# A change to a kernel

A Trainium2 kernel in raw Bass. Each change is traced through the code before it is run; then its result is given, and at the end why.

## The inputs

From the reference program:

~~~python
kernel_name = 'mk_vit_tower_cls_d1_tok_img1024_r4_01a92c'
~~~

The reference program's inputs, by name, type and shape:

~~~text
x: float32 [16, 96, 96, 3]
cls_tok: float32 [1, 1, 256]
L0_tok_W_proj: float32 [256, 768]
L0_tok_b_proj: float32 [256]
L0_tok_pos_emb: float32 [36, 256]
L0_attn_Wq: float32 [256, 256]
L0_attn_Wk: float32 [256, 256]
L0_attn_Wv: float32 [256, 256]
L0_attn_Wo: float32 [256, 256]
L0_attn_bo: float32 [256]
L0_attn_betas: float32 [1, 4, 1, 1]
L0_attn_mem: float32 [4, 64, 64]
L0_attn_z: float32 [4, 64, 1]
L0_ffn_ln_gamma: float32 [256]
L0_ffn_ln_beta: float32 [256]
L0_ffn_router_w: float32 [8, 256]
L0_ffn_w12: float32 [8, 2048, 256]
L0_ffn_w3: float32 [8, 256, 1024]
~~~

## The kernel

This version passes the check below. Parts that the changes do not touch are left out, as marked.

~~~python
from contextlib import ExitStack
import numpy as np
import concourse.bass as bass
from concourse import mybir
F32 = mybir.dt.float32
F32R = mybir.dt.float32r
BF16 = mybir.dt.bfloat16
U32 = mybir.dt.uint32
ALU = mybir.AluOpType
ACT = mybir.ActivationFunctionType
AX_X = mybir.AxisListType.X
P = 128
D = 256
KD = D // P
IMAGES, SIDE, PATCH, CHANNELS = 16, 96, 16, 3
NPATCH = (SIDE // PATCH) ** 2
S = NPATCH + 1
T = IMAGES * S
KE = PATCH * PATCH * CHANNELS // P
IMG_PER_GROUP = P // S
G_ROWS = IMG_PER_GROUP * S
GROUPS = -(-T // G_ROWS)
ROWS = [min(G_ROWS, T - g * G_ROWS) for g in range(GROUPS)]
HEADS, HD = 4, 64
HALF = GROUPS // 2 * G_ROWS + 1
EXPERTS, TOPK = 8, 2
F = 1024
FC = F // P
CAP = -(-T * TOPK * 5 // (4 * EXPERTS))
NS = CAP
TILE_SLOTS = (P, NS - P)
LANES = (P, 48)
ROW = 288
TOP_AT, TOPI_AT, TOKEN_AT = D, D + 8, D + 16
AREA = 640
SCATTER_ROWS = (P, 64)
PIECE = 2 * KD * P
STEPS = EXPERTS * FC
EPS = 1e-5
FAR = 4096.0
MASKED = -3.0e38
def vit_tower(nc, xT, wpT, pos_cls, bias_rows, wqkvoT, bo, betas, mem_diag, z4, gamma, beta, routerT, w12T, w3T,
              c_mask, c_before, c_ident, c_token, c_head, c_expert, c_area, out):
    with ExitStack() as ctx:
        def sb(name, shape, dt=F32):
            return ctx.enter_context(nc.sbuf_tensor(name, shape, dt))
        def sem(name):
            return ctx.enter_context(nc.semaphore(name))
        bank = [ctx.enter_context(nc.psum_tensor(f"bank{i}", [P, 512], F32)) for i in range(8)]
        rows_dram = nc.dram_tensor("token_rows", (EXPERTS * AREA, ROW), F32, kind="Internal").ap()
# ... lines 51 to 64 left out
        gamma_t = sb("gamma_t", [P, KD])
# ... lines 66 to 69 left out
        unused = sb("unused", [1, 8])
        w12 = [sb(f"w12_{b}", [P, FC * PIECE]) for b in range(2)]
        w3 = [sb(f"w3_{b}", [P, FC, D]) for b in range(2)]
        dense = ExitStack()
        def sb1(name, shape, dt=F32):
            return dense.enter_context(nc.sbuf_tensor(name, shape, dt))
# ... lines 76 to 80 left out
        before = sb1("before", [G_ROWS, G_ROWS])
        x_flat = sb1("x_flat", [P, GROUPS * KE * G_ROWS])
        x_sb = x_flat[:, :].rearrange("p (g k c) -> p g k c", g=GROUPS, k=KE)
        x_taken = [0]
        def in_x_space(rows, a, b, c):
            start = x_taken[0]
            x_taken[0] += a * b * c
            return x_flat[0:rows, start:start + a * b * c].rearrange("p (a b c) -> p a b c", a=a, b=b)
# ... lines 89 to 91 left out
        area_row = sb1("area_row", [1, EXPERTS])
# ... lines 93 to 102 left out
        TP = GROUPS * G_ROWS
        WP, XG = KE * D, KE * G_ROWS
# ... lines 105 to 133 left out
        rstd2 = sb1("rstd2", [G_ROWS, GROUPS])
        minus_half = sb1("minus_half", [G_ROWS, 1])
        dense.close()
        w12.append(sb("w12_2", [P, FC * PIECE]))
        xb = [sb(f"xb{b}", [P, KD, NS]) for b in range(2)]
        sg = sb("sg", [P, 2, NS])
        hid = sb("hid", [P, 4, NS])
        yT = sb("yT", [P, KD, NS])
        w_slot = sb("w_slot", [P, EXPERTS, 2])
        slot_token = sb("slot_token", [P, EXPERTS, 2], U32)
        yw = [[sb(f"yw{b}_{s}", [P, D]) for s in range(2)] for b in range(2)]
        in_wp = [sem(f"in_wp{n}") for n in range(2)]
        in_x = [sem(f"in_x{g}") for g in range(GROUPS)]
# ... lines 147 to 220 left out
        w3_in = [sem(f"w3_in{b}") for b in range(2)]
        xT_in_psum = sem("xT_in_psum")
        xb_done = sem("xb_done")
        slots_done = sem("slots_done")
        gate_up_in_psum = sem("gate_up_in_psum")
        silu_done = sem("silu_done")
        hid_done = sem("hid_done")
        down_done = sem("down_done")
        last_half = sem("last_half")
        last_yT_done = sem("last_yT_done")
        yT_done = sem("yT_done")
        y_in_psum = sem("y_in_psum")
        yw_done = [sem(f"yw_done{s}") for s in range(2)]
        scattered = [[sem(f"scattered{b}_{s}") for s in range(2)] for b in range(2)]
        def cols(g):
            return slice(g * G_ROWS, g * G_ROWS + ROWS[g])
        WIDE = [(m, n) for n in range(2) for m in range(2)]
        QK_BANK = (6, 7, 0, 1)
        WP_HALVES = (slice(0, KE // 2), slice(KE // 2, KE))
        def half(n):
            return (slice(0, HALF), slice(HALF, T))[n]
        WIDTH = (HALF, T - HALF)
        MEM_HALF = (slice(0, HALF - 2), slice(HALF - 2, T))
        DEN_HALF = (slice(0, GROUPS // 2 * G_ROWS), slice(GROUPS // 2 * G_ROWS, T))
        HALF_GROUPS = (range(0, GROUPS // 2), range(GROUPS // 2, GROUPS))
        S_BANK = ((2, 3), (0, 1))
        PT_BANK = 4
        PV_BANK, WO_BANK = 5, 6
        ROUTER_BANKS = (7, 7, 7, 3, 2, 0)
        block = ctx.enter_context(nc.Block())
        @block.sync
        def _(sp):
# ... lines 253 to 269 left out
            sp.dma_start(head_rows[:, :, :], c_head).then_inc(in_attn, 16)
            sp.dma_start(gamma_t[:, :], gamma).then_inc(in_ffn, 16)
            sp.dma_start(beta_t[:, :], beta).then_inc(in_ffn, 16)
            sp.dma_start(router_sb[:, :, :], routerT).then_inc(in_ffn, 16)
            sp.dma_start(before[:, :], c_before).then_inc(in_ffn, 16)
            sp.dma_start(expert_iota[:, :], c_expert.partition_broadcast(G_ROWS)).then_inc(in_ffn, 16)
            sp.dma_start(expert_of[:, :], c_expert.partition_broadcast(P)).then_inc(in_ffn, 16)
            sp.dma_start(area_row[:, :], c_area).then_inc(in_ffn, 16)
            sp.dma_start(token_info[:, :], c_token).then_inc(in_ffn, 16)
            sp.wait_ge(rows_cleared, 1)
# ... lines 280 to 283 left out
            for b in range(2):
                sp.dma_start(w12[b][:, :], w12T[b]).then_inc(w12_in[b], 16)
                sp.dma_start(w3[b][:, :, :], w3T[b]).then_inc(w3_in[b], 16)
            for g in range(GROUPS):
                sp.wait_ge(h2_done, g + 1)
# ... lines 289 to 294 left out
                    s, at = lo // P, lo % P
                    sp.dma_start(rows_in[at:at + hi - lo, e, s, :], rows_dram[e * AREA + lo:e * AREA + hi, :]).then_inc(rows_back[e], 16)
            for e in range(2, EXPERTS):
                if e >= 3:
                    sp.wait_ge(gate_up_in_psum, FC * (e - 2))
                sp.dma_start(w12[e % 3][:, :], w12T[e]).then_inc(w12_in[e % 3], 16)
                sp.wait_ge(down_done, FC * (e - 1))
                sp.dma_start(w3[e % 2][:, :, :], w3T[e]).then_inc(w3_in[e % 2], 16)
            for b in range(2):
                for s in range(2):
                    sp.wait_ge(scattered[b][s], 16 * EXPERTS // 2)
            sp.wait_ge(h2_stored, 16 * GROUPS)
        @block.tensor
        def _(pe):
            E_BANK, T_BANK, V_BANK = (0, 1), (2, 3), (4, 5)
            def embed(g):
                R = ROWS[g]
# ... lines 312 to 316 left out
                for k in range(KE):
# ... lines 318 to 322 left out
                    mm = pe.matmul(o, x_lo[g % 2][:, k, :], wp_hi[:, k, :], start=False, stop=(k == KE - 1))
                mm.then_inc(embed_done, 1)
            def turn_hn(g):
                R = ROWS[g]
                if g == 0:
                    pe.wait_ge(in_ident, 16)
                pe.wait_ge(hn_done, g + 1)
                if g >= 2:
                    pe.wait_ge(hnT_lo_done, g - 1)
                for k in range(KD):
                    tr = pe.transpose(bank[T_BANK[g % 2]][:, k * P:k * P + R], hn[0:R, g, k * P:(k + 1) * P], ident[0:R, 0:R])
                tr.then_inc(hnT_in_psum, 1)
            def value(g):
# ... lines 336 to 344 left out
                for k in range(KD):
                    pe.matmul(o, hnT_hi[:, k, full], w_hi[:, 2, k, :], start=(k == 0), stop=False)
                    pe.matmul(o, hnT_hi[:, k, full], w_lo[:, 2, k, :], start=False, stop=False)
                    mm = pe.matmul(o, hnT_lo[:, k, full], w_hi[:, 2, k, :], start=False, stop=(k == KD - 1))
                mm.then_inc(v_in_psum, 1)
            def keep_warm(passes):
                pe.wait_ge(in_wp[0], 16)
                for n in range(passes):
                    pe.matmul(bank[7][:, :], wp_sb[:, 0, 0:P], wp_sb[:, 0:2, :].rearrange("p k d -> p (k d)"), start=True, stop=True)
            def project_in(which, n):
                m, hf = WIDE[n]
                o, rows = bank[QK_BANK[n]][:, 0:WIDTH[hf]], slice(m * P, (m + 1) * P)
                if which == 1:
                    pe.wait_ge(q_done, n + 1)
                for k in range(KD):
                    pe.matmul(o, w_hi[:, which, k, rows], hnT_hi[:, k, half(hf)], start=(k == 0), stop=False)
                    pe.matmul(o, w_hi[:, which, k, rows], hnT_lo[:, k, half(hf)], start=False, stop=False)
                    mm = pe.matmul(o, w_lo[:, which, k, rows], hnT_hi[:, k, half(hf)], start=False, stop=(k == KD - 1))
                mm.then_inc(qk_in_psum, 1)
# ... lines 364 to 381 left out
            def memory_den(hf):
                pe.wait_ge(v_done, GROUPS)
                pe.wait_ge(sq_done, 2 * hf + 2)
                if hf == 1:
                    pe.wait_ge(den_read, 1)
                for g in HALF_GROUPS[hf]:
                    for m in range(2):
                        mm = pe.matmul(bank[PT_BANK][0:ROWS[g], g * HEADS:(g + 1) * HEADS], sqT[:, m, cols(g)], z_sb[:, m, :],
                                       start=(m == 0), stop=(m == 1))
                mm.then_inc(den_in_psum, 1)
            def turn_den(hf):
                pe.wait_ge(den_done, hf + 1)
                for n, g in enumerate(HALF_GROUPS[hf]):
                    R = ROWS[g]
                    tr = pe.transpose(bank[(PV_BANK, PT_BANK)[hf]][0:2 * HEADS, n * G_ROWS:n * G_ROWS + R],
                                      den_split[0:R, g, :, :].bitcast(F32).rearrange("p s h -> p (s h)"), ident[0:R, 0:R])
                tr.then_inc(denT_in_psum, 1)
            def memory(n):
                m, hf = WIDE[n]
                tokens = MEM_HALF[hf]
                W = tokens.stop - tokens.start
# ... lines 403 to 412 left out
            def score(g):
                R = ROWS[g]
# ... lines 415 to 425 left out
            def turn_probs(g):
                R = ROWS[g]
                pe.wait_ge(pn_done, g + 1)
                if g == 0:
                    pe.wait_ge(denT_done, 2)
                if g >= 1:
                    pe.wait_ge(pT_done, g)
                for hd in range(HEADS):
                    tr = pe.transpose(bank[PT_BANK][0:R, hd * R:(hd + 1) * R], probs[0:R, g % 2, hd, 0:R], ident[0:R, 0:R])
                tr.then_inc(pT_in_psum, 1)
            def attend(g):
                R = ROWS[g]
                pe.wait_ge(pT_done, g + 1)
                if g == 0:
                    pe.wait_ge(memgate_done, 4)
                if g >= 1:
                    pe.wait_ge(ao_done, g)
                for hd in range(HEADS):
                    rows = slice(HD * (hd % 2), HD * (hd % 2) + HD)
                    mm = pe.matmul(bank[PV_BANK][rows, (hd // 2) * R:(hd // 2 + 1) * R],
                                   v_sb[0:R, g, hd * HD:(hd + 1) * HD], probsT[0:R, g % 2, hd, 0:R], start=True, stop=True)
                mm.then_inc(pv_done, 1)
            def pass_time(o, passes):
                for n in range(passes):
                    pe.matmul(o, wp_sb[:, 0, 0:P], wp_sb[:, 0, :][:, 0:o.shape[-1]], start=True, stop=True)
            def project(g):
                R = ROWS[g]
# ... lines 453 to 464 left out
            def turn_xn(g):
                R = ROWS[g]
# ... lines 467 to 477 left out
            def route(g):
                R = ROWS[g]
                if g <= 2:
                    pe.wait_ge(exp_done, GROUPS - 1)
                    pass_time(bank[3][:, 0:240], 1)
                pe.wait_ge(xnT_done, g + 1)
                for k in range(KD):
                    mm = pe.matmul(bank[ROUTER_BANKS[g]][0:R, 2 * P:2 * P + EXPERTS], xnT[:, g % 2, k, 0:R],
                                   router_sb[:, k, :], start=(k == 0), stop=(k == KD - 1))
                mm.then_inc(logits_in_psum, 1)
            def count(g):
                R = ROWS[g]
                o = bank[ROUTER_BANKS[g]][0:R, 2 * P + EXPERTS:2 * P + 2 * EXPERTS]
                pe.wait_ge(logits_read, g + 1)
                pe.matmul(o, ones_bf[0:1, 0:R], area_bf[:, :], start=True, stop=False)
                for past in range(g):
                    pe.matmul(o, ones_bf[:, 0:R], hot[:, past, :], start=False, stop=False)
                pe.wait_ge(hot_done, g + 1)
                pe.matmul(o, before_bf[0:R, 0:R], hot[0:R, g, :], start=False, stop=True).then_inc(count_done, 1)
# ... lines 497 to 522 left out
            GU_BANK, YT_BANK, XB_BANK, Y_BANK = (0, 1, 2, 7), (3, 4), 5, 6
            def turn_x(e):
                pe.wait_ge(rows_back[e], 48)
                if e >= 1:
                    pe.wait_ge(xb_done, KD * e)
                for k in range(KD):
                    x_bank = bank[Y_BANK if e == 0 and k == 1 else XB_BANK]
                    for s, n in enumerate(TILE_SLOTS):
                        tr = pe.transpose(x_bank[:, k * D + s * P:k * D + s * P + n], rows_in[0:n, e, s, k * P:(k + 1) * P],
                                          ident[0:n, 0:n])
                    if e == 0 and k == 0:
                        tr.then_inc(xT_in_psum, 1)
                tr.then_inc(xT_in_psum, 1)
            def gate_up(e, fc):
                step, b = FC * e + fc, e % 2
                if fc == 0:
                    pe.wait_ge(w12_in[e % 3], 16 * (e // 3) + 16)
                    pe.wait_ge(xb_done, KD * (e + 1))
                if step >= len(GU_BANK):
                    pe.wait_ge(hid_done, step - len(GU_BANK) + 1)
                w = w12[e % 3][:, fc * PIECE:(fc + 1) * PIECE].rearrange("p (n k f) -> p n k f", n=2, k=KD)
                for part in range(2):
                    o = bank[GU_BANK[step % len(GU_BANK)]][:, part * NS:(part + 1) * NS]
                    for k in range(KD):
                        mm = pe.matmul(o, w[:, part, k, :], xb[b][:, k, :], start=(k == 0), stop=(k == KD - 1))
                mm.then_inc(gate_up_in_psum, 1)
            def down(e, fc):
                step = FC * e + fc
                pe.wait_ge(hid_done, step + 1)
                if fc == 0:
                    pe.wait_ge(w3_in[e % 2], 16 * (e // 2) + 16)
                    if e >= 1:
                        pe.wait_ge(yT_done, KD * e)
                for k in range(KD):
                    mm = pe.matmul(bank[YT_BANK[k]][:, 0:NS], w3[e % 2][:, fc, k * P:(k + 1) * P], hid[:, step % 4, :],
                                   start=(fc == 0), stop=(fc == FC - 1))
                    if step == STEPS - 1 and k == 0:
                        mm.then_inc(last_half, 1)
                mm.then_inc(down_done, 1)
            def turn_y(e):
                pe.wait_ge(yT_done, KD * (e + 1))
                if e >= 1:
                    pe.wait_ge(yw_done[1], e)
                for s, n in enumerate(TILE_SLOTS):
                    for k in range(KD):
                        tr = pe.transpose(bank[Y_BANK][0:n, s * D + k * P:s * D + (k + 1) * P], yT[:, k, s * P:s * P + n], ident[:, :])
                tr.then_inc(y_in_psum, 1)
            def turn_last_y():
                e = EXPERTS - 1
                pe.wait_ge(yT_done, KD * e + 1)
                pe.wait_ge(last_yT_done, 1)
                pe.wait_ge(yw_done[1], e)
                for s, n in enumerate(TILE_SLOTS):
                    for k in range(KD):
                        tr = pe.transpose(bank[(Y_BANK, XB_BANK)[s]][0:n, k * P:(k + 1) * P], yT[:, k, s * P:s * P + n], ident[:, :])
                    tr.then_inc(y_in_psum, 1)
            def keep_busy(passes):
                pe.wait_ge(w12_in[0], 16)
                pe.wait_ge(h2_done, GROUPS)
                for n in range(passes):
                    pe.matmul(bank[Y_BANK][:, :], w12[0][:, 0:P], w12[0][:, 0:512], start=True, stop=True)
            keep_busy(7)
            turn_x(0)
            for e in range(EXPERTS):
                for fc in range(FC):
                    gate_up(e, fc)
                    if fc >= 2:
                        down(e, fc - 2)
                    elif e >= 1:
                        down(e - 1, FC - 2 + fc)
                    if e >= 1 and fc == 2:
                        turn_y(e - 1)
                    if fc == 5 and e + 1 < EXPERTS:
                        turn_x(e + 1)
            down(EXPERTS - 1, FC - 2)
            down(EXPERTS - 1, FC - 1)
            turn_last_y()
        @block.scalar
        def _(act):
# ... lines 602 to 604 left out
            def copy_hnT(g):
                R = ROWS[g]
                act.wait_ge(hnT_in_psum, g + 1)
                if g == 0:
                    act.wait_ge(hnT_pad, 1)
                act.activation(hnT_hi[:, :, cols(g)], bank[2 + g % 2][:, 0:2 * P].rearrange("p (k c) -> p k c", k=KD)[:, :, 0:R],
                               ACT.Copy).then_inc(hnT_done, 1)
            def copy_v(g):
                R = ROWS[g]
                act.wait_ge(v_in_psum, g + 1)
                act.activation(v_sb[0:R, g, :], bank[4 + g % 2][0:R, 0:D], ACT.Copy).then_inc(v_done, 1)
            def split_x(g):
                act.wait_ge(in_x[g], 16)
                if g >= 2:
                    act.wait_ge(embed_done, g - 1)
                act.activation(x_hi[g % 2], x_sb[:, g, :, :], ACT.Copy).then_inc(x_hi_done, 1)
            def split_wp(n):
                act.wait_ge(in_wp[n], 16)
                act.activation(wp_hi[:, WP_HALVES[n], :], wp_sb[:, WP_HALVES[n], :], ACT.Copy).then_inc(wp_hi_done, 1)
            def split_w(which):
                act.wait_ge(in_w[0 if which == 2 else 1], 16)
                act.activation(w_hi[:, which, :, :], w_sb[:, which, :, :], ACT.Copy).then_inc(w_hi_done, 1)
            def copy_q(n):
                m, hf = WIDE[n]
                act.wait_ge(qk_in_psum, n + 1 + 2 * hf)
                act.activation(qT[:, m, half(hf)], bank[QK_BANK[n]][:, 0:WIDTH[hf]], ACT.Copy).then_inc(q_done, 1)
            def exp_q(n):
                m, hf = WIDE[n]
                act.wait_ge(qneg_done, n + 1)
                act.activation(qneg[:, m, half(hf)], qneg[:, m, half(hf)], ACT.Exp).then_inc(qexp_done, 1)
            def copy_k(n):
                m, hf = WIDE[n]
                act.wait_ge(qk_in_psum, n + 3 + 2 * hf)
                act.activation(kT[:, m, half(hf)], bank[QK_BANK[n]][:, 0:WIDTH[hf]], ACT.Copy).then_inc(k_done, 1)
            split_wp(0)
            split_x(0)
# ... lines 641 to 662 left out
            def turn_copy(hf):
                act.wait_ge(denT_in_psum, hf + 1)
                act.activation(denT[:, DEN_HALF[hf]], bank[(PV_BANK, PT_BANK)[hf]][0:2 * HEADS, 0:DEN_HALF[hf].stop - DEN_HALF[hf].start], ACT.Copy).then_inc(denT_done, 1)
# ... lines 666 to 672 left out
            def softmax(t):
                R = ROWS[t]
                act.wait_ge(max_done, t + 1)
                if t >= 2:
                    act.wait_ge(pT_in_psum, t - 1)
                for hd in range(HEADS):
                    a = act.activation(probs[0:R, t % 2, hd, 0:R], bank[S_BANK[t % 2][hd % 2]][0:R, (hd // 2) * R:(hd // 2 + 1) * R], ACT.Exp,
                                       bias=negmax[0:R, t, hd:hd + 1], accum_out=psums[0:R, t, hd:hd + 1])
                a.then_inc(exp_done, 1)
            def copy_probsT(g):
                R = ROWS[g]
                act.wait_ge(pT_in_psum, g + 1)
                if g >= 2:
                    act.wait_ge(pv_done, g - 1)
                act.activation(probsT[0:R, g % 2, :, 0:R], bank[PT_BANK][0:R, 0:HEADS * R].rearrange("p (h c) -> p h c", h=HEADS),
                               ACT.Copy).then_inc(pT_done, 1)
            def copy_xnT(g):
                R = ROWS[g]
                act.wait_ge(xnT_in_psum, g + 1)
                if g >= 2:
                    act.wait_ge(logits_in_psum, g - 1)
                if g == 0:
                    act.wait_ge(in_ffn, 128)
                for k in range(KD):
                    a = act.activation(xnT[:, g % 2, k, 0:R], bank[ROUTER_BANKS[g]][:, k * P:k * P + R], ACT.Identity,
                                       scale=gamma_t[:, k:k + 1], bias=beta_t[:, k:k + 1])
                a.then_inc(xnT_done, 1)
            def copy_gate(n):
                act.wait_ge(gate_in_psum, n + 1)
                if n >= 2:
                    act.wait_ge(mem_done, n - 1)
                tokens = MEM_HALF[WIDE[n][1]]
                W = tokens.stop - tokens.start
                act.activation(memgate[:, n % 2, 0:W], bank[PV_BANK][:, 0:W], ACT.Copy).then_inc(memgate_done, 1)
            softmax(0)
            copy_gate(0)
# ... lines 709 to 718 left out
            GU_BANK, YT_BANK, XB_BANK, Y_BANK = (0, 1, 2, 7), (3, 4), 5, 6
            def take_tokens(e):
                act.wait_ge(xT_in_psum, e + 2)
                for k in range(KD):
                    act.activation(xb[e % 2][:, k, :], bank[XB_BANK][:, k * D:k * D + NS], ACT.Identity,
                                   scale=gamma_t[:, k:k + 1], bias=beta_t[:, k:k + 1]).then_inc(xb_done, 1)
            def weigh():
                act.wait_ge(gap_done, 1)
                act.activation(e1[:, :, :], gap[:, :, :], ACT.Exp).then_inc(e1_done, 1)
            def silu(e, fc):
                step = FC * e + fc
                act.wait_ge(gate_up_in_psum, step + 1)
                if step >= 2:
                    act.wait_ge(hid_done, step - 1)
                act.activation(sg[:, step % 2, :], bank[GU_BANK[step % len(GU_BANK)]][:, 0:NS], ACT.Silu).then_inc(silu_done, 1)
            def take_yT(e):
                act.wait_ge(down_done, FC * (e + 1))
                if e >= 1:
                    act.wait_ge(y_in_psum, e)
                for k in range(KD):
                    act.activation(yT[:, k, :], bank[YT_BANK[k]][:, 0:NS], ACT.Copy).then_inc(yT_done, 1)
            def outputs(e):
                b = e % 2
                act.wait_ge(y_in_psum, e + 1)
                for s, n in enumerate(TILE_SLOTS):
                    if e == 0:
                        act.wait_ge(slots_cleared, 1)
                        act.wait_ge(slots_done, 1)
                    if e >= 2:
                        act.wait_ge(scattered[b][s], 16 * (e // 2))
                    act.activation(yw[b][s][0:n, :], bank[Y_BANK][0:n, s * D:(s + 1) * D], ACT.Copy,
                                   scale=w_slot[0:n, e, s:s + 1]).then_inc(yw_done[s], 1)
            act.activation(unused[:, :], area_row[:, :], ACT.Silu)
            act.wait_ge(rows_sent, 16 * 2 * GROUPS)
            for lo, hi in ((P, P + LANES[1]), (P + LANES[1], NS)):
                act.dma_start(rows_in[lo - P:hi - P, 0, 1, :], rows_dram[lo:hi, :]).then_inc(rows_back[0], 16)
            act.wait_ge(xT_in_psum, 1)
            act.activation(xb[0][:, 0, :], bank[XB_BANK][:, 0:NS], ACT.Identity, scale=gamma_t[:, 0:1], bias=beta_t[:, 0:1]).then_inc(xb_done, 1)
            for e in range(EXPERTS):
                for fc in range(FC):
                    silu(e, fc)
                    if e == 0 and fc == 4:
                        weigh()
                    if e >= 1 and fc == 1:
                        take_yT(e - 1)
                    if e >= 1 and fc == 3:
                        outputs(e - 1)
                    if e + 1 < EXPERTS and fc == 6:
                        take_tokens(e + 1)
            e = EXPERTS - 1
            act.wait_ge(last_half, 1)
            act.wait_ge(y_in_psum, e)
            act.activation(yT[:, 0, :], bank[YT_BANK[0]][:, 0:NS], ACT.Copy).then_inc(yT_done, 1)
            act.wait_ge(y_in_psum, e + 1)
            act.wait_ge(scattered[e % 2][0], 16 * (e // 2))
            act.activation(yw[e % 2][0][0:P, :], bank[Y_BANK][0:P, 0:D], ACT.Copy, scale=w_slot[0:P, e, 0:1]).then_inc(yw_done[0], 1)
        @block.vector
        def _(dve):
            steps = [0]
            def then(ins):
                steps[0] += 1
                ins.then_inc(dve_step, 1)
                dve.wait_ge(dve_step, steps[0])
# ... lines 782 to 790 left out
            def norm1(g):
                R = ROWS[g]
                dve.wait_ge(rstd1_done, g + 1)
                dve.tensor_scalar(hn[0:R, g, :], h[0:R, g, :], mv1[0:R, g, 0:1], rstd1[0:R, g:g + 1],
                                  ALU.subtract, ALU.mult).then_inc(hn_done, 1)
            def split_x(g):
                dve.wait_ge(x_hi_done, g + 1)
                dve.tensor_tensor(x_lo[g % 2], x_sb[:, g, :, :], x_hi[g % 2].bitcast(F32), ALU.subtract).then_inc(x_lo_done, 1)
            def split_hnT(g):
                R = ROWS[g]
                dve.wait_ge(hnT_done, g + 1)
                dve.tensor_tensor(hnT_lo[:, :, cols(g)], bank[2 + g % 2][:, 0:2 * P].rearrange("p (k c) -> p k c", k=KD)[:, :, 0:R],
                                  hnT_hi[:, :, cols(g)].bitcast(F32), ALU.subtract).then_inc(hnT_lo_done, 1)
            def split_wp(n):
                ks = WP_HALVES[n]
                dve.wait_ge(wp_hi_done, n + 1)
                dve.tensor_tensor(wp_lo[:, ks, :], wp_sb[:, ks, :], wp_hi[:, ks, :].bitcast(F32),
                                  ALU.subtract).then_inc(wp_lo_done, 1)
            def split_w(n):
                which = (2, 0, 1)[n]
                dve.wait_ge(w_hi_done, n + 1)
                dve.tensor_tensor(w_lo[:, which, :, :], w_sb[:, which, :, :], w_hi[:, which, :, :].bitcast(F32),
                                  ALU.subtract).then_inc(w_lo_done, 1)
            split_wp(0)
            split_x(0)
# ... lines 816 to 819 left out
            for g in range(GROUPS):
                R = ROWS[g]
# ... lines 822 to 837 left out
            def q_min(n):
                m, hf = WIDE[n]
                dve.wait_ge(q_done, n + 1)
                dve.tensor_scalar(qneg[:, m, half(hf)], qT[:, m, half(hf)], 0.0, None, ALU.min).then_inc(qneg_done, 1)
            def feature(n):
                m, hf = WIDE[n]
                dve.wait_ge(qexp_done, n + 1)
                dve.scalar_tensor_tensor(out=sqT[:, m, half(hf)], in0=qT[:, m, half(hf)], scalar=0.0,
                                         in1=qneg[:, m, half(hf)], op0=ALU.max, op1=ALU.add).then_inc(sq_done, 1)
# ... lines 847 to 869 left out
            def row_max(g):
                R = ROWS[g]
                dve.wait_ge(s_in_psum, g + 1)
                for hh in range(2):
                    max_ins = dve.tensor_reduce(negmax[0:R, g, hh::2], bank[S_BANK[g % 2][hh]][0:R, 0:2 * R].rearrange("p (h c) -> p h c", h=2),
                                                AX_X, ALU.max)
                then(max_ins)
                dve.tensor_scalar(negmax[0:R, g, :], negmax[0:R, g, :], -1.0, None, ALU.mult).then_inc(max_done, 1)
# ... lines 878 to 891 left out
            def memory_part(n, m, hf):
                dve.wait_ge(memgate_done, n + 1)
                dve.wait_ge(mem_in_psum, n + 1)
                tokens = MEM_HALF[hf]
                W = tokens.stop - tokens.start
                dve.tensor_tensor(memT[:, m, tokens], bank[6 + n % 2][:, 0:W], memgate[:, n % 2, 0:W], ALU.mult).then_inc(mem_done, 1)
            def normalise(g):
                R = ROWS[g]
                dve.wait_ge(exp_done, g + 1)
                then(dve.reciprocal(psums[0:R, g, :], psums[0:R, g, :]))
                then(dve.tensor_tensor(psums[0:R, g, :], psums[0:R, g, :], keep[0:R, :], ALU.mult))
                dve.tensor_tensor(probs[0:R, g % 2, :, 0:R], probs[0:R, g % 2, :, 0:R],
                                  psums[0:R, g, :].unsqueeze(2).broadcast_to([R, HEADS, R]), ALU.mult).then_inc(pn_done, 1)
            def add_memory(g):
                R = ROWS[g]
                dve.wait_ge(pv_done, g + 1)
                if g == 0:
                    dve.wait_ge(mem_done, 4)
                if g >= 2:
                    dve.wait_ge(wo_done, g - 1)
                dve.tensor_tensor(aoT[:, g % 2, :, 0:R], bank[PV_BANK][:, 0:2 * R].rearrange("p (m c) -> p m c", m=2),
                                  memT[:, :, cols(g)], ALU.add).then_inc(ao_done, 1)
            def residual(g):
                R = ROWS[g]
                dve.wait_ge(wo_done, g + 1)
                dve.tensor_tensor(h2[0:R, g, :], bank[WO_BANK][0:R, 0:D], h[0:R, g, :], ALU.add).then_inc(h2_done, 1)
                dve.wait_ge(h2_done, g + 1)
                then(dve.bn_stats(stats[0:R, g, :], h2[0:R, g, :]))
                then(dve.bn_aggr(mv2[0:R, g, :], stats[0:R, g, :]))
                dve.tensor_scalar(var2[0:R, g:g + 1], mv2[0:R, g, 1:2], 1.0 + EPS, EPS * EPS, ALU.mult, ALU.add).then_inc(var2_done, 1)
            def norm2(g):
                R = ROWS[g]
                dve.wait_ge(rstd2_done, g + 1)
                dve.tensor_scalar(rowbuf[0:R, g, 0:D], h2[0:R, g, :], mv2[0:R, g, 0:1], rstd2[0:R, g:g + 1],
                                  ALU.subtract, ALU.mult).then_inc(xn_done, 1)
            def rank(g):
                R = ROWS[g]
# ... lines 929 to 936 left out
                then(dve.tensor_tensor(hots[0:R, :, :], expert_iota[0:R, :].unsqueeze(1).broadcast_to([R, 2, EXPERTS]),
                                       top_i[:, 0:2].unsqueeze(2).broadcast_to([R, 2, EXPERTS]), ALU.is_equal))
                dve.tensor_tensor(hot[0:R, g, :], hots[0:R, 0, :], hots[0:R, 1, :], ALU.add).then_inc(hot_done, 1)
            def send(g):
                R = ROWS[g]
                dve.wait_ge(count_done, g + 1)
                then(dve.tensor_tensor(placed[0:R, :, :], hots[0:R, :, :],
                                       bank[ROUTER_BANKS[g]][0:R, 2 * P + EXPERTS:2 * P + 2 * EXPERTS].unsqueeze(1).broadcast_to([R, 2, EXPERTS]), ALU.mult))
                with nc.allow_low_precision(reason="whole row numbers, one of them not zero"):
                    dve.tensor_reduce(dest[0:R, g, :], placed[0:R, :, :], AX_X, ALU.add).then_inc(dest_done, 1)
            GU_BANK, YT_BANK, XB_BANK = (0, 1, 2, 7), (3, 4), 5
            invert_den(0)
# ... lines 949 to 962 left out
                for lag, stage in order:
                    if 0 <= t - lag < GROUPS and not (stage == row_max and t - lag < 2):
                        stage(t - lag)
                if t in (2, 3):
                    for n in (2 * t - 4, 2 * t - 3):
                        memory_part(n, *WIDE[n])
            for b in range(2):
                for s in range(2):
                    clear_ins = dve.memset(yw[b][s][:, :], 0.0)
            clear_ins.then_inc(slots_cleared, 1)
            dve.wait_ge(xT_in_psum, 2)
            dve.tensor_scalar(xb[0][:, 1, :], bank[6][:, D:D + NS], gamma_t[:, 1:2], beta_t[:, 1:2], ALU.mult, ALU.add).then_inc(xb_done, 1)
            def slots_before():
                for e in range(EXPERTS):
                    dve.wait_ge(rows_back[e], 48)
                for k in range(2):
                    dve.tensor_tensor(chosen[:, k, :, :], rows_in[:, :, :, TOPI_AT + k].bitcast(U32),
                                      expert_of[:, :].unsqueeze(2).broadcast_to([P, EXPERTS, 2]), ALU.is_equal)
                dve.tensor_scalar(slot_token[:, :, :], rows_in[:, :, :, TOKEN_AT], FAR, None, ALU.add)
                dve.tensor_tensor(gap[:, :, :], rows_in[:, :, :, TOP_AT + 1], rows_in[:, :, :, TOP_AT], ALU.subtract).then_inc(gap_done, 1)
            def slots_after():
                dve.wait_ge(e1_done, 1)
                then(dve.tensor_tensor(chosen[:, 1, :, :], chosen[:, 1, :, :], e1[:, :, :], ALU.mult))
                dve.tensor_scalar(e1[:, :, :], e1[:, :, :], 1.0, 1e-12, ALU.add, ALU.add)
                then(dve.tensor_tensor(w_slot[:, :, :], chosen[:, 0, :, :], chosen[:, 1, :, :], ALU.add))
                then(dve.reciprocal(e1[:, :, :], e1[:, :, :]))
                dve.tensor_tensor(w_slot[:, :, :], w_slot[:, :, :], e1[:, :, :], ALU.mult).then_inc(slots_done, 1)
            def hidden(e, fc):
                step = FC * e + fc
                dve.wait_ge(silu_done, step + 1)
                if step >= 4:
                    dve.wait_ge(down_done, step - 3)
                dve.tensor_tensor(hid[:, step % 4, :], bank[GU_BANK[step % len(GU_BANK)]][:, NS:2 * NS], sg[:, step % 2, :],
                                  ALU.mult).then_inc(hid_done, 1)
            for e in range(EXPERTS):
                for fc in range(FC):
                    hidden(e, fc)
                    if e == 0 and fc == 3:
                        slots_before()
                    if e == 0 and fc == 5:
                        slots_after()
            e, n = EXPERTS - 1, TILE_SLOTS[1]
            dve.wait_ge(down_done, STEPS)
            dve.wait_ge(y_in_psum, e)
            dve.tensor_copy(yT[:, 1, :], bank[YT_BANK[1]][:, 0:NS]).then_inc(last_yT_done, 1)
            dve.wait_ge(y_in_psum, e + 2)
            dve.wait_ge(scattered[e % 2][1], 16 * (e // 2))
            dve.tensor_scalar(yw[e % 2][1][0:n, :], bank[XB_BANK][0:n, 0:D], w_slot[0:n, e, 1:2], None, ALU.mult).then_inc(yw_done[1], 1)
        @block.gpsimd
        def _(pool):
            pool.memset(rowbuf[:, :, :], 0.0).then_inc(rowbuf_set, 1)
            pool.wait_ge(in_pos, 32)
            pool.tensor_tensor(pos[:, :], pos[:, :], bias[:, :], ALU.add).then_inc(pos_done, 1)
            pool.wait_ge(consts_set, 1)
            for g in range(GROUPS):
                R = ROWS[g]
                pool.wait_ge(var1_done, g + 1)
                pool.tensor_tensor(rstd1[0:R, g:g + 1], var1[0:R, g:g + 1], minus_half[0:R, :], ALU.pow).then_inc(rstd1_done, 1)
            def send(g):
                n = -(-ROWS[g] // 16) * 16
                pool.wait_ge(dest_done, g + 1)
                if g == 0:
                    pool.wait_ge(area_cleared, 16)
                for k in range(TOPK):
                    pool.indirect_dma_start(out=rows_dram, out_offset=bass.IndirectOffsetOnAxis(ap=dest[0:n, g, k:k + 1], axis=0),
                                            in_=rowbuf[0:n, g, :], in_offset=None, bounds_check=EXPERTS * AREA - 1,
                                            oob_is_err=False).then_inc(rows_sent, 16)
            for t in range(GROUPS + 2):
                if t < GROUPS:
                    R = ROWS[t]
# ... lines 1033 to 1036 left out
            def scatter(e, s):
                b, n = e % 2, SCATTER_ROWS[s]
                pool.wait_ge(yw_done[s], e + 1)
                if e == 0:
                    pool.wait_ge(slots_done, 1)
                pool.indirect_dma_start(out=out, out_offset=bass.IndirectOffsetOnAxis(ap=slot_token[0:n, e, s:s + 1], axis=0),
                                        in_=yw[b][s][0:n, :], in_offset=None, bounds_check=T - 1, oob_is_err=False,
                                        compute_op=ALU.add).then_inc(scattered[b][s], 16)
            pool.wait_ge(h2_stored, 16 * GROUPS)
            for e in range(EXPERTS):
# ... lines 1047 to 1051 left out
def _constants():
    q = np.arange(G_ROWS)
    seen = (q[:, None] // S == q[None, :] // S) & (q[:, None] >= q[None, :])
    mask = np.where(seen, 0, MASKED).astype(np.float32)
    before = (q[:, None] < q[None, :]).astype(np.float32)
    expert = np.arange(EXPERTS, dtype=np.float32)
    token = (np.minimum(q[:, None] + G_ROWS * np.arange(GROUPS)[None, :], T) - FAR).astype(np.float32)
    head = np.zeros((2, HEADS, 2, P), np.float32)
    for n in range(HEADS):
        head[:, n, n // 2, n % 2 * HD:(n % 2 + 1) * HD] = 1
    return [mask, before, np.eye(P, dtype=np.float32), token, head.reshape(2 * HEADS, 2, P), expert, AREA * expert[None, :]]
def kernel(x, cls_tok, L0_tok_W_proj, L0_tok_b_proj, L0_tok_pos_emb, L0_attn_Wq, L0_attn_Wk, L0_attn_Wv, L0_attn_Wo,
# ... lines 1064 to 1068 left out
    def to_partitions(a, k):
        return a.reshape(k, P, -1).transpose(1, 0, 2)
# ... lines 1071 to 1080 left out
        rows = slice(n % 2 * HD, (n % 2 + 1) * HD)
# ... lines 1082 to 1084 left out
    arrays = [
        tokens.transpose(0, 3, 2, 1),
        to_partitions(np.asarray(L0_tok_W_proj).T, KE),
        np.tile(image_rows, (IMG_PER_GROUP, 1)),
        np.tile(bias_rows, (IMG_PER_GROUP, 1)),
# ... lines 1090 to 1098 left out
    for n, a in enumerate(arrays):
        a = np.ascontiguousarray(a)
        inputs[f"in{n}"] = a
        args.append(nc.dram_tensor(f"in{n}", a.shape, mybir.dt.from_np(a.dtype), kind="ExternalInput").ap())
    args.append(nc.dram_tensor("out", (T, D), F32, kind="ExternalOutput").ap())
# ... lines 1104 to 1107 left out
~~~

## The check

Each version is built for the chip and then run in the instruction-level simulator with its race detector on. The run must end, and the outputs must be finite and agree with the reference within bounds. A version can fail by a data race, a semaphore race, a deadlock, NaN or inf, wrong values, a read of memory that it has not written, or a refusal by the build. The simulator fills memory that was never written with NaN and refuses most reads of bytes that still belong to an earlier tile.

## Change 1, to the kernel above

~~~diff
--- before.py
+++ after.py
@@ -36,6 +36,7 @@
 SCATTER_ROWS = (P, 64)
 PIECE = 2 * KD * P
 STEPS = EXPERTS * FC
+W3_PARTS = 4
 EPS = 1e-5
 FAR = 4096.0
 MASKED = -3.0e38
@@ -137,7 +138,11 @@
         w12.append(sb("w12_2", [P, FC * PIECE]))
         xb = [sb(f"xb{b}", [P, KD, NS]) for b in range(2)]
         sg = sb("sg", [P, 2, NS])
-        hid = sb("hid", [P, 4, NS])
+        hid = sb("hid", [P, 2, NS])
+        hid_split = sb("hid_split", [P, 4, 2 * NS], F32R)
+        w3_hi = [sb(f"w3_hi{b}", [P, FC, D], F32R) for b in range(2)]
+        w3_lo = [sb(f"w3_lo{b}", [P, FC, D], F32R) for b in range(2)]
+        y_lo = sb("y_lo", [P, KD, NS])
         yT = sb("yT", [P, KD, NS])
         w_slot = sb("w_slot", [P, EXPERTS, 2])
         slot_token = sb("slot_token", [P, EXPERTS, 2], U32)
@@ -227,7 +232,11 @@
         hid_done = sem("hid_done")
         down_done = sem("down_done")
         last_half = sem("last_half")
-        last_yT_done = sem("last_yT_done")
+        hid_hi_done = sem("hid_hi_done")
+        hid_lo_done = sem("hid_lo_done")
+        w3_hi_done = sem("w3_hi_done")
+        w3_lo_done = sem("w3_lo_done")
+        y_lo_done = sem("y_lo_done")
         yT_done = sem("yT_done")
         y_in_psum = sem("y_in_psum")
         yw_done = [sem(f"yw_done{s}") for s in range(2)]
@@ -298,7 +307,7 @@
                 if e >= 3:
                     sp.wait_ge(gate_up_in_psum, FC * (e - 2))
                 sp.dma_start(w12[e % 3][:, :], w12T[e]).then_inc(w12_in[e % 3], 16)
-                sp.wait_ge(down_done, FC * (e - 1))
+                sp.wait_ge(w3_lo_done, W3_PARTS * (e - 1))
                 sp.dma_start(w3[e % 2][:, :, :], w3T[e]).then_inc(w3_in[e % 2], 16)
             for b in range(2):
                 for s in range(2):
@@ -548,14 +557,16 @@
                 mm.then_inc(gate_up_in_psum, 1)
             def down(e, fc):
                 step = FC * e + fc
-                pe.wait_ge(hid_done, step + 1)
+                pe.wait_ge(hid_lo_done, step + 1)
                 if fc == 0:
-                    pe.wait_ge(w3_in[e % 2], 16 * (e // 2) + 16)
+                    pe.wait_ge(w3_lo_done, W3_PARTS * (e + 1))
                     if e >= 1:
                         pe.wait_ge(yT_done, KD * e)
                 for k in range(KD):
-                    mm = pe.matmul(bank[YT_BANK[k]][:, 0:NS], w3[e % 2][:, fc, k * P:(k + 1) * P], hid[:, step % 4, :],
-                                   start=(fc == 0), stop=(fc == FC - 1))
+                    o, rows = bank[YT_BANK[k]][:, 0:2 * NS], slice(k * P, (k + 1) * P)
+                    pe.matmul(o, w3_hi[e % 2][:, fc, rows], hid_split[:, step % 4, :], start=(fc == 0), stop=False, skip_group_check=True)
+                    mm = pe.matmul(o[:, 0:NS + 1], w3_lo[e % 2][:, fc, rows], hid_split[:, step % 4, 0:NS + 1], start=False,
+                                   stop=(fc == FC - 1), skip_group_check=True)
                     if step == STEPS - 1 and k == 0:
                         mm.then_inc(last_half, 1)
                 mm.then_inc(down_done, 1)
@@ -569,8 +580,7 @@
                 tr.then_inc(y_in_psum, 1)
             def turn_last_y():
                 e = EXPERTS - 1
-                pe.wait_ge(yT_done, KD * e + 1)
-                pe.wait_ge(last_yT_done, 1)
+                pe.wait_ge(yT_done, KD * EXPERTS)
                 pe.wait_ge(yw_done[1], e)
                 for s, n in enumerate(TILE_SLOTS):
                     for k in range(KD):
@@ -586,11 +596,14 @@
             for e in range(EXPERTS):
                 for fc in range(FC):
                     gate_up(e, fc)
-                    if fc >= 2:
+                    if e >= 1 and fc < 2:
+                        down(e - 1, FC - 2 + fc)
+                    if fc == 3:
+                        down(e, 0)
+                        down(e, 1)
+                    if fc >= 4:
                         down(e, fc - 2)
-                    elif e >= 1:
-                        down(e - 1, FC - 2 + fc)
-                    if e >= 1 and fc == 2:
+                    if e >= 1 and fc == 3:
                         turn_y(e - 1)
                     if fc == 5 and e + 1 < EXPERTS:
                         turn_x(e + 1)
@@ -731,12 +744,30 @@
                 if step >= 2:
                     act.wait_ge(hid_done, step - 1)
                 act.activation(sg[:, step % 2, :], bank[GU_BANK[step % len(GU_BANK)]][:, 0:NS], ACT.Silu).then_inc(silu_done, 1)
-            def take_yT(e):
-                act.wait_ge(down_done, FC * (e + 1))
+            def hid_hi(e, fc):
+                step = FC * e + fc
+                act.wait_ge(hid_done, step + 1)
+                if step >= 4:
+                    act.wait_ge(down_done, step - 3)
+                act.activation(hid_split[:, step % 4, 0:NS], hid[:, step % 2, :], ACT.Copy).then_inc(hid_hi_done, 1)
+            def split_w3(e, n):
+                chunk = slice(n * FC // W3_PARTS, (n + 1) * FC // W3_PARTS)
+                if n == 0:
+                    act.wait_ge(w3_in[e % 2], 16 * (e // 2) + 16)
+                    if e >= 2:
+                        act.wait_ge(down_done, FC * (e - 1))
+                act.activation(w3_hi[e % 2][:, chunk, :], w3[e % 2][:, chunk, :], ACT.Copy).then_inc(w3_hi_done, 1)
+            def take_y_lo(e):
+                if e == EXPERTS - 1:
+                    act.wait_ge(last_half, 1)
+                else:
+                    act.wait_ge(down_done, FC * (e + 1))
                 if e >= 1:
-                    act.wait_ge(y_in_psum, e)
+                    act.wait_ge(yT_done, KD * e)
                 for k in range(KD):
-                    act.activation(yT[:, k, :], bank[YT_BANK[k]][:, 0:NS], ACT.Copy).then_inc(yT_done, 1)
+                    if k == KD - 1:
+                        act.wait_ge(down_done, FC * (e + 1))
+                    act.activation(y_lo[:, k, :], bank[YT_BANK[k]][:, NS:2 * NS], ACT.Copy).then_inc(y_lo_done, 1)
             def outputs(e):
                 b = e % 2
                 act.wait_ge(y_in_psum, e + 1)
@@ -748,10 +779,12 @@
                         act.wait_ge(scattered[b][s], 16 * (e // 2))
                     act.activation(yw[b][s][0:n, :], bank[Y_BANK][0:n, s * D:(s + 1) * D], ACT.Copy,
                                    scale=w_slot[0:n, e, s:s + 1]).then_inc(yw_done[s], 1)
-            act.activation(unused[:, :], area_row[:, :], ACT.Silu)
+            act.activation(unused[:, 0:KD], gamma_t[0:1, :], ACT.Silu)
             act.wait_ge(rows_sent, 16 * 2 * GROUPS)
             for lo, hi in ((P, P + LANES[1]), (P + LANES[1], NS)):
                 act.dma_start(rows_in[lo - P:hi - P, 0, 1, :], rows_dram[lo:hi, :]).then_inc(rows_back[0], 16)
+            for n in range(W3_PARTS):
+                split_w3(0, n)
             act.wait_ge(xT_in_psum, 1)
             act.activation(xb[0][:, 0, :], bank[XB_BANK][:, 0:NS], ACT.Identity, scale=gamma_t[:, 0:1], bias=beta_t[:, 0:1]).then_inc(xb_done, 1)
             for e in range(EXPERTS):
@@ -760,15 +793,16 @@
                     if e == 0 and fc == 4:
                         weigh()
                     if e >= 1 and fc == 1:
-                        take_yT(e - 1)
-                    if e >= 1 and fc == 3:
+                        take_y_lo(e - 1)
+                    hid_hi(e, fc)
+                    if e >= 1 and fc == 4:
                         outputs(e - 1)
+                    if e + 1 < EXPERTS and fc in (2, 3, 5, 7):
+                        split_w3(e + 1, (2, 3, 5, 7).index(fc))
                     if e + 1 < EXPERTS and fc == 6:
                         take_tokens(e + 1)
             e = EXPERTS - 1
-            act.wait_ge(last_half, 1)
-            act.wait_ge(y_in_psum, e)
-            act.activation(yT[:, 0, :], bank[YT_BANK[0]][:, 0:NS], ACT.Copy).then_inc(yT_done, 1)
+            take_y_lo(e)
             act.wait_ge(y_in_psum, e + 1)
             act.wait_ge(scattered[e % 2][0], 16 * (e // 2))
             act.activation(yw[e % 2][0][0:P, :], bank[Y_BANK][0:P, 0:D], ACT.Copy, scale=w_slot[0:P, e, 0:1]).then_inc(yw_done[0], 1)
@@ -966,10 +1000,23 @@
                 if t in (2, 3):
                     for n in (2 * t - 4, 2 * t - 3):
                         memory_part(n, *WIDE[n])
+            def rest_w3(e, n):
+                chunk = slice(n * FC // W3_PARTS, (n + 1) * FC // W3_PARTS)
+                dve.wait_ge(w3_hi_done, W3_PARTS * e + n + 1)
+                dve.tensor_tensor(w3_lo[e % 2][:, chunk, :], w3[e % 2][:, chunk, :], w3_hi[e % 2][:, chunk, :].bitcast(F32),
+                                  ALU.subtract).then_inc(w3_lo_done, 1)
+            def sum_y(e):
+                if e >= 1:
+                    dve.wait_ge(y_in_psum, e)
+                for k in range(KD):
+                    dve.wait_ge(y_lo_done, KD * e + k + 1)
+                    dve.tensor_tensor(yT[:, k, :], bank[YT_BANK[k]][:, 0:NS], y_lo[:, k, :], ALU.add).then_inc(yT_done, 1)
             for b in range(2):
                 for s in range(2):
                     clear_ins = dve.memset(yw[b][s][:, :], 0.0)
             clear_ins.then_inc(slots_cleared, 1)
+            for n in range(W3_PARTS):
+                rest_w3(0, n)
             dve.wait_ge(xT_in_psum, 2)
             dve.tensor_scalar(xb[0][:, 1, :], bank[6][:, D:D + NS], gamma_t[:, 1:2], beta_t[:, 1:2], ALU.mult, ALU.add).then_inc(xb_done, 1)
             def slots_before():
@@ -990,21 +1037,27 @@
             def hidden(e, fc):
                 step = FC * e + fc
                 dve.wait_ge(silu_done, step + 1)
-                if step >= 4:
-                    dve.wait_ge(down_done, step - 3)
-                dve.tensor_tensor(hid[:, step % 4, :], bank[GU_BANK[step % len(GU_BANK)]][:, NS:2 * NS], sg[:, step % 2, :],
+                dve.tensor_tensor(hid[:, step % 2, :], bank[GU_BANK[step % len(GU_BANK)]][:, NS:2 * NS], sg[:, step % 2, :],
                                   ALU.mult).then_inc(hid_done, 1)
+            def hid_lo(e, fc):
+                step = FC * e + fc
+                dve.wait_ge(hid_hi_done, step + 1)
+                dve.tensor_tensor(hid_split[:, step % 4, NS:2 * NS], hid[:, step % 2, :], hid_split[:, step % 4, 0:NS].bitcast(F32),
+                                  ALU.subtract).then_inc(hid_lo_done, 1)
             for e in range(EXPERTS):
                 for fc in range(FC):
                     hidden(e, fc)
+                    if e >= 1 and fc == 1:
+                        sum_y(e - 1)
+                    hid_lo(e, fc)
+                    if e + 1 < EXPERTS and fc in (2, 3, 5, 7):
+                        rest_w3(e + 1, (2, 3, 5, 7).index(fc))
                     if e == 0 and fc == 3:
                         slots_before()
                     if e == 0 and fc == 5:
                         slots_after()
             e, n = EXPERTS - 1, TILE_SLOTS[1]
-            dve.wait_ge(down_done, STEPS)
-            dve.wait_ge(y_in_psum, e)
-            dve.tensor_copy(yT[:, 1, :], bank[YT_BANK[1]][:, 0:NS]).then_inc(last_yT_done, 1)
+            sum_y(e)
             dve.wait_ge(y_in_psum, e + 2)
             dve.wait_ge(scattered[e % 2][1], 16 * (e // 2))
             dve.tensor_scalar(yw[e % 2][1][0:n, :], bank[XB_BANK][0:n, 0:D], w_slot[0:n, e, 1:2], None, ALU.mult).then_inc(yw_done[1], 1)
~~~

### Trace

1. The hunks, in diff order.
- `W3_PARTS = 4`.
- SBUF after `dense.close()`: `hid` shrinks to 2 slots. `hid_split` (4 slots of 2·NS), `w3_hi`, `w3_lo` (two each, all F32R) and `y_lo` are new.
- Semaphores: `last_yT_done` goes; five come.
- SP: the w3 reload waits on `w3_lo_done`, not `down_done`.
- PE `down`: two matmuls per k into banks 3 and 4, columns 0:2NS and 0:NS+1. `turn_last_y` has one wait. The schedule of `down` and `turn_y` moves.
- ACT: `hid_hi`, `split_w3` and `take_y_lo` replace `take_yT`. The dummy Silu reads `gamma_t`. `outputs` moves to fc 4.
- DVE: `rest_w3`, `sum_y` and `hid_lo`. `hidden` loses its `down_done` wait.

2. Sizes. T = 592, CAP = 185, so NS = 185, 2·NS = 370 and NS+1 = 186. 370 fp32 columns take 1480 bytes of a 2048-byte bank. `hid_split` takes 5920 bytes per partition; `w3_hi` and `w3_lo` take 32768 together; `y_lo` takes 1480. The printed late buffers reach about 68 KB past the start of the dense space. With 48 KiB of `w12[0..1]` and `w3` and the other named buffers this stays far below about 208 KiB.

3. Are the new operands legal and the sum right? `hid_split[..., 0:NS]` is the rounded hid and `NS:2*NS` the rest. `w3_hi` times both halves lands in columns 0:185 and 185:370. `w3_lo` times columns 0:186 adds the remaining first-order part; column 185 receives `w3_lo` times the first rest column, which is a proper product term. `start=(fc == 0)` sits only on the first, widest matmul, and the second adds into columns already set. The Trainium skill's PSUM page says `first_mm` clears bits for the whole bank by quadrant; no other group is open in bank 3 or 4, so nothing is lost. `sum_y` takes one PSUM input and one SBUF input. Finite and accurate.

4. Can `hid` with 2 slots be overwritten early? `hidden(10)` writes slot 0, last used at step 8. Its readers are ACT `hid_hi(8)` and DVE `hid_lo(8)`. `hid_lo(8)` waits `hid_hi_done` ≥ 9 on DVE itself, before `hidden(10)`, and DVE is a strict FIFO. The read of `hid` in `hid_lo` after the write in `hidden` is ordered through `hid_done`, ACT, `hid_hi_done`, so it is not a bare same-engine read after write.

5. Is the removed `down_done` wait of `hidden` replaced? The buffer PE reads is now `hid_split`. `hid_hi(4)` waits `down_done` ≥ 1 before writing slot 0; `hid_hi(63)` waits ≥ 60, which is `down` of step 59, same slot. `hid_lo` writes the other half only after `hid_hi_done`, so it inherits that order. PE waits `hid_lo_done` ≥ step+1, covering both halves.

6. w3 halves. `split_w3(0, 0)` waits `w3_in[0]` ≥ 16; the chunks are 0:2, 2:4, 4:6, 6:8. `rest_w3(0, n)` waits `w3_hi_done` ≥ n+1. For e = 2, SP waits `w3_lo_done` ≥ 4, so both readers of `w3[0]` are done; PE no longer reads `w3`. ACT `split_w3(2, 0)` waits `w3_in[0]` ≥ 32 and `down_done` ≥ 8, so PE has left `w3_hi[0]` and `w3_lo[0]`. For e = 7, SP waits 24 = parts of experts 0 to 5, matching reuse of `w3[1]`. `down(1, 0)` waits `w3_lo_done` ≥ 8. Each value is met only by a full set, since ACT and DVE each issue their parts in order.

7. Does the new order deadlock? Trip e = 0. PE: gate_up 0, 1, 2, 3, down 0, 1, gate_up 4, down 2, gate_up 5, down 3, `turn_x(1)`, gate_up 6, down 4, gate_up 7, down 5. ACT runs silu then `hid_hi` for each step. `hid_hi(4)` needs down 0, which needs `hid_lo(0)` and `w3_lo_done` ≥ 4; both precede. `weigh` at fc 4 needs `gap_done` from `slots_before`, which DVE issues after `hid_lo(3)`, before `hidden(4)`. `slots_before` needs rows loaded by SP ahead of its weight loop and, for part of expert 0, by ACT ahead of `split_w3(0, n)`. It closes.

8. Trip e = 1. PE: gate_up 8, down 6, gate_up 9, down 7, gate_up 10, 11, down 8, 9, `turn_y(0)`, gate_up 12. ACT after silu 9 does `take_y_lo(0)`, waiting `down_done` ≥ 8: down 7 needs only `hid_lo_done` ≥ 8, met in trip 0. DVE after `hidden(9)` does `sum_y(0)`, then `hid_lo(9)`; ACT's `hid_hi(9)` comes after `take_y_lo`. `hid_hi(12)` needs down 8, which needs `yT_done` ≥ 2 from `sum_y(0)`; present. gate_up 12 needs `hid_done` ≥ 9. `outputs(0)` at fc 4 comes after `turn_y(0)`, which PE issues before gate_up 12. `turn_y(1)` needs `yw_done[1]` ≥ 1 from `outputs(0)`, one expert earlier. No cycle.

9. Last expert. `take_y_lo(7)` reads bank 3 after `last_half`, while PE may write bank 4; for k = 1 it waits `down_done` ≥ 64. `sum_y(7)` waits `y_in_psum` ≥ 7, met by `turn_y(6)` at fc 3. `turn_last_y` waits `yT_done` ≥ 16, all sixteen now from DVE, so the dropped `last_yT_done` is covered. It raises `y_in_psum` to 8, then 9; ACT reads bank 6 at 8 while PE writes bank 5, and DVE reads bank 5 at 9.

10. Do ACT and DVE meet in banks 3 or 4? `take_y_lo` reads bank `YT_BANK[k]`, then increments `y_lo_done`; `sum_y` waits KD·e+k+1 before reading that bank. ACT is then on the other bank. PE re-enters only at `yT_done` ≥ KD·e. `y_lo` is rewritten only after `yT_done` ≥ KD·e, and `yT` only after `y_in_psum` ≥ e. No collision.

11. The overlay. New buffers lie on the dense space, and `yw` moves from about 25 KB to about 64 KB into it. ACT writes `w3_hi` after `rows_sent` ≥ 192, when DVE, PE and Pool work of the dense phase is behind it; DVE writes `w3_lo` after that. The dummy Silu no longer reads dense `area_row`; `gamma_t` is a lasting buffer ACT has already waited for under `in_ffn`. The DVE memset of `yw` waits on no row DMA, and an h2 store may still read h2. Whether `rowbuf`, `dest` or `h2` lie there is in left-out lines, so this stays open without a printed fault.

12. Start of the expert phase: `xb_done` still needs ACT's and DVE's first halves, both now after the w3 split of expert 0. That split waits only on SP's early load and, for DVE's part, on ACT's, so it adds delay only.

13. Weighing. No printed step gives a fault; the residue is the overlay of step 11, a possible data race. The riskiest new access is `hid_split` reuse, closed by `act.wait_ge(down_done, step - 3)`. The forecast is a pass.

Verdict before the run: it passes the check (chance of passing: 75 in 100).

### Result

The version passed the check. It also gave the right result on a Trainium2 chip.

## Why change 1 passed

A near version failed with a data race:

~~~text
RaceCondition: Single-core race (core 0)
WRITE(w3_hi0) without proper synchronization with prior op READ(area_row) which is Activation instruction #88, but this WRITE is only synchronized with Activation instructions through #87.
Prior Instruction I-1645 : ACT Activation out=[dt.float32@unused_set:[[8, 1], [1, 8]]] in=[dt.float32@area_row_set:[[8, 1], [1, 8]], 0, 1, 0] func=ActivationFunctionType.Silu 
Current Instruction I-1653 : ACT Activation out=[dt.float32r@w3_hi0_set+1536:[[2048, 128], [1, 512]]] in=[dt.float32@w3_0_set+1536:[[2048, 128], [1, 512]], 0, 1, 0] func=ActivationFunctionType.Copy  update:S[w3_hi_done]++1
~~~

From that version to this one:

~~~diff
--- before.py
+++ after.py
@@ -780,5 +780,5 @@
                     act.activation(yw[b][s][0:n, :], bank[Y_BANK][0:n, s * D:(s + 1) * D], ACT.Copy,
                                    scale=w_slot[0:n, e, s:s + 1]).then_inc(yw_done[s], 1)
-            act.activation(unused[:, :], area_row[:, :], ACT.Silu)
+            act.activation(unused[:, 0:KD], gamma_t[0:1, :], ACT.Silu)
             act.wait_ge(rows_sent, 16 * 2 * GROUPS)
             for lo, hi in ((P, P + LANES[1]), (P + LANES[1], NS)):
~~~

The easiest place to break was ACT's dummy Silu before the expert phase. Its near form, `act.activation(unused[:, :], area_row[:, :], ACT.Silu)`, reads a dense buffer and increments no semaphore. `w3_hi` now lies over those bytes.

The message names the pair: I-1645 reads `area_row`; I-1653 writes `w3_hi0` at element 1536, which is chunk 3 of `split_w3(0, n)`. The write is ordered only through Activation #87, and the Silu is #88. `act.wait_ge(rows_sent, 16 * 2 * GROUPS)` cannot cover it, because nothing in that chain follows the Silu.

The rule comes from the message: issue order alone on ACT does not order an earlier Activation instruction's read before a later Activation instruction's write of the same bytes. `act.activation(unused[:, 0:KD], gamma_t[0:1, :], ACT.Silu)` reads a buffer allocated outside `dense`, which nothing overlays; `act.wait_ge(in_ffn, 128)` covered its load.

The kernel before the change has the same `area_row` read. Likely protection: its late buffers sum to 29488 bytes, while the hit chunk starts about 34368 bytes past the same start, so none reached `area_row` (allocator padding and start not printed).

The trace in hindsight. The forecast was right. One remark in step 1 is false: `turn_last_y` has two waits, `pe.wait_ge(yT_done, KD * EXPERTS)` and the kept `pe.wait_ge(yw_done[1], e)`; nothing later rests on it. Step 11 decided it: the Silu "no longer reads dense `area_row`", which is exactly the near version's fault. Step 13 ranked `hid_split` reuse as riskiest instead, which no run shows.

Step 4 leans on "DVE is a strict FIFO" for `hid` slot 0; by the message, FIFO order alone would not do. The firmer line is `dve.wait_ge(hid_hi_done, step + 1)` in `hid_lo(9)`: ACT has by then seen `hid_done` from `hidden(9)`, issued after `hid_lo(8)`.

Step 11's doubt about `rowbuf`, `dest` and `h2` under the moved `yw` rested on left-out lines; the check found no race there. The chip's right result shows only those runs.

To carry over. When new buffers are laid over a closed allocation scope, list every late read or write of the old buffers, dummy warm-up instructions included, and check that each one's completion is observed by a wait or an explicit drain before the overlaying write, even on the same engine.
